# A change to a kernel

A Trainium2 kernel in raw Bass. Each change is traced through the code before it is run; then its result is given, and at the end why.

## The inputs

From the reference program:

~~~python
kernel_name = 'mk_rec_standalone_d1_rec_r8_3c8f42'
~~~

The reference program's inputs, by name, type and shape:

~~~text
r_dense: float32 [2048, 13]
r_sparse_idx: int32 [2048, 26]
L0_rec_emb: float32 [26, 12500, 64]
L0_rec_Wb0: float32 [13, 512]
L0_rec_bb0: float32 [512]
L0_rec_Wb1: float32 [512, 256]
L0_rec_bb1: float32 [256]
L0_rec_Wb2: float32 [256, 64]
L0_rec_bb2: float32 [64]
L0_rec_Wt0: float32 [415, 512]
L0_rec_bt0: float32 [512]
L0_rec_Wt1: float32 [512, 256]
L0_rec_bt1: float32 [256]
L0_rec_Wt2: float32 [256, 1]
L0_rec_bt2: float32 [1]
~~~

## The kernel

This version passes the check below. Parts that the changes do not touch are left out, as marked.

~~~python
from contextlib import ExitStack
import concourse.bass as bass
from concourse import mybir
import numpy as np
ALU = mybir.AluOpType
ACT = mybir.ActivationFunctionType
F32 = mybir.dt.float32
I32 = mybir.dt.int32
U8 = mybir.dt.uint8
P = 128
BATCH = 2048
TABLES = 26
VOCAB = 12500
DIM = 64
DENSE = 13
B0, B1 = 512, 256
T0, T1 = 512, 256
STEP = 2 * P
STEPS = BATCH // STEP
CHUNK = 4 * P
CHUNKS = BATCH // CHUNK
FIRST_CHUNKS = CHUNKS // 2
VECS = TABLES + 1
DSLOT = TABLES
SLOTS = 32
DELTAS = (VECS - 1) // 2
WRAP = VECS + DELTAS
PAIR_TILES = 3
PAIR_ROWS = DELTAS * VECS // PAIR_TILES
D_ROWS = DIM + 1
BOTTOM_LOADS = 7
RUNS = [(t, min(4, TABLES - t)) for t in range(0, TABLES, 4)]
NR = len(RUNS)
FETCHED = TABLES - 1
GATHERED = [min(n, FETCHED - t) for t, n in RUNS]
HEAD = 4
HEAD_COLS = 2 * RUNS[HEAD][0]
STEP_COLS = 2 * FETCHED
ROW_BYTES = 4 * DIM
PARTS = 4
PART = P // PARTS
HALF = 16
def top_row_order():
    order = np.full((PAIR_TILES + 1, P), DIM + DELTAS * VECS + 1, np.int64)
    for delta in range(1, DELTAS + 1):
        for i in range(VECS):
            j = (i + delta) % VECS
            hi, lo = max(i, j), min(i, j)
            tile, row = divmod((delta - 1) * VECS + i, PAIR_ROWS)
            order[tile, row] = DIM + hi * (hi - 1) // 2 + lo
    order[PAIR_TILES, 0:DIM] = np.arange(DIM)
    order[PAIR_TILES, DIM] = DIM + DELTAS * VECS
    return order
def build(nc, x, idx, fetch_idx, emb, wb0, bb0, wb1, bb1, wb2, bb2, wt0, wt1, bt1, wt2, bt2, out):
    emb_rows = emb.rearrange("t v d -> (t v) d")
    emb_bytes = emb.rearrange("t v d -> (t v d)").bitcast(U8)
    with ExitStack() as ctx:
        def sb(name, shape, dt=F32):
            return ctx.enter_context(nc.sbuf_tensor(name, shape, dt))
        def ps(name, shape):
            return ctx.enter_context(nc.psum_tensor(name, shape, F32))
        def sem(name):
            return ctx.enter_context(nc.semaphore(name))
        wb0_sb = sb("wb0_sb", [DENSE, B0])
        wb1_sb = sb("wb1_sb", [P, B0 // P, B1])
        wb2_sb = sb("wb2_sb", [P, B1 // P, DIM])
        wt0_sb = sb("wt0_sb", [P, PAIR_TILES + 1, T0])
        wt1_sb = sb("wt1_sb", [P, T0 // P, T1])
        bb0_sb = sb("bb0_sb", [P, B0 // P])
        bb1_sb = sb("bb1_sb", [P, B1 // P])
        bb2_sb = sb("bb2_sb", [DIM, 1])
        bt1_sb = sb("bt1_sb", [1, T1])
        wt2_sb = sb("wt2_sb", [P, T1])
        bt2_sb = sb("bt2_sb", [P, 1])
        ident = sb("ident", [P, P])
        ones = sb("ones", [P, P])
        idx_raw = sb("idx_raw", [P, STEPS * STEP_COLS], I32)
        idx_neg = sb("idx_neg", [P, STEPS * STEP_COLS], I32)
        idx_base = sb("idx_base", [P, STEPS * STEP_COLS], I32)
        idx_row = sb("idx_row", [P, STEPS * STEP_COLS], I32)
        idx_step = sb("idx_step", [P, STEP_COLS], I32)
        fetch_raw = sb("fetch_raw", [2 * PARTS, STEPS * PART], I32)
        fetch_neg = sb("fetch_neg", [2 * PARTS, STEPS * PART], I32)
# ... lines 84 to 89 left out
        d_t = sb("d_t", [D_ROWS, 2, P])
        rows = sb("rows", [P, TABLES, 2 * DIM])
        vecs_st = sb("vecs_st", [P, P, SLOTS])
        vecs_mv = sb("vecs_mv", [P, P, 2, VECS])
        gram_s = [sb(f"gram_s{u}", [P, WRAP * SLOTS]) for u in range(2)]
        feat = sb("feat", [P, 2, DELTAS * VECS])
        feat_t = sb("feat_t", [PAIR_ROWS, 2, PAIR_TILES, P])
        ht0_t = sb("ht0_t", [P, T0 // P, P])
        ht1_w = sb("ht1_w", [P, T1])
        logits = sb("logits", [P, 2 * STEPS])
        probs = sb("probs", [P, 2 * STEPS])
        ps_turn = [ps(f"ps_turn{b}", [P, 4, P]) for b in range(2)]
        ps_gram = ps("ps_gram", [P, 2, 512])
        ps_feat = [ps(f"ps_feat{u}", [P, 4, P]) for u in range(2)]
# ... lines 104 to 108 left out
        top_loaded = sem("top_loaded")
# ... lines 110 to 114 left out
        idx_done = sem("idx_done")
        head_staged = sem("head_staged")
        rest_staged = sem("rest_staged")
        gathers_begun = sem("gathers_begun")
        rows_landed = [sem(f"rows_landed{r}") for r in range(NR)]
        rows_landed_last = [[sem(f"rows_landed_last{h}_{r}") for r in range(NR)] for h in range(2)]
        rows_turned = sem("rows_turned")
        fetch_idx_loaded = sem("fetch_idx_loaded")
        fetch_done = sem("fetch_done")
        fetch_landed = [[[sem(f"fetch_landed{h}_{side}_{q}") for q in range(PARTS // 2)] for side in range(2)]
# ... lines 125 to 134 left out
        vecs_act = sem("vecs_act")
        vecs_dve = sem("vecs_dve")
        gram_summed = sem("gram_summed")
        gram_turned = sem("gram_turned")
        feat_packed = sem("feat_packed")
        feat_turned = sem("feat_turned")
        feat_moved = sem("feat_moved")
        t0_summed = sem("t0_summed")
# ... lines 143 to 151 left out
        def top_0_blocks(u, side):
            if side == 0:
                return ps_t0[:, 0:2 * P].rearrange("p (m c) -> p m c", m=2)
            return ps_feat[u][:, 0:2, :]
# ... lines 156 to 161 left out
                yield vecs_mv[part, :, h, first:first + n].rearrange("p c t -> p t c"), bank[part, 0:n, :]
        def unit_products(n):
            return ps_gram[:, :, 0:HALF * VECS].rearrange("p b (c v) -> p v b c", v=VECS)[:, 0:n]
        def turned_half(h, r):
            first, n = RUNS[r]
            part = slice(DIM * h, DIM * (h + 1))
            return (vecs_st[part, :, first:first + n].rearrange("p c t -> p t c"),
                    ps_turn[(h * NR + r) % 2][part, 0:n, :])
        def load_places(engine, h, q, i):
            _, places = nc.values_load_multi_w_load_instructions(
                fetch_at[h * PARTS + q:h * PARTS + q + 1, bass.ds(i * PART, PART)], engines=(engine,),
# ... lines 173 to 182 left out
        def _(sp):
            sp.dma_start(idx_raw[:, 0:STEP_COLS], idx[:, 0:STEP_COLS]).then_inc(idx_loaded, 16)
            sp.dma_start(fetch_raw[:, :], fetch_idx).then_inc(fetch_idx_loaded, 16)
            sp.dma_start(idx_raw[:, STEP_COLS:], idx[:, STEP_COLS:]).then_inc(idx_rest_loaded, 16)
            sp.dma_start(wb0_sb[:, :], wb0).then_inc(bottom_loaded, 16)
            sp.dma_start(wb1_sb[:, :, :], wb1.rearrange("(k p) n -> p k n", p=P)).then_inc(bottom_loaded, 16)
            sp.dma_start(wb2_sb[:, :, :], wb2.rearrange("(k p) n -> p k n", p=P)).then_inc(bottom_loaded, 16)
            sp.dma_start(wt0_sb[:, :, :], wt0.rearrange("k p n -> p k n")).then_inc(top_loaded, 16)
            sp.dma_start(wt1_sb[:, :, :], wt1.rearrange("(k p) n -> p k n", p=P)).then_inc(top_loaded, 16)
            sp.wait_ge(fetch_done, 4)
            with sp.Fori(0, STEPS // 2) as k:
                for side in range(2):
                    sp.wait_ge(fetched_moved, k * 2 + (side + 1))
                    for q in range(PARTS):
                        places = load_places(mybir.EngineType.SP, 0, q, k * 2 + side)
                        for j in range(PART):
                            sp.dma_start(landing(side, 0, q * PART + j), emb_bytes[bass.ds(places[j], ROW_BYTES)])\
                                .then_inc(fetch_landed[0][side][q // 2], 16)
            sp.wait_ge(probs_ready, 1)
            sp.dma_start(out.rearrange("(p n) -> p n", p=P), probs[:, :]).then_inc(out_stored, 16)
            sp.wait_ge(out_stored, 16)
        @block.gpsimd
        def _(pool):
            nc.gpsimd.iota(idx_base[:, :], [[0, STEPS], [VOCAB, FETCHED], [0, 2]], base=0,
                           channel_multiplier=0).then_inc(base_ready, 1)
            pool.wait_ge(filled, 1)
            nc.gpsimd.affine_select(out=ident[:, :], in_=ones[:, :], pattern=[[-1, P]], compare_op=ALU.is_equal,
# ... lines 210 to 213 left out
            def begin(i, staged, hi):
                pool.wait_ge(staged, i + 1)
                pool.wait_ge(rows_turned, i * NR + hi)
                pool.sem_inc(gathers_begun, 1)
            def gather(t, h, landed):
                c = 2 * t + h
                nc.gpsimd.indirect_dma_start(
                    rows[:, t, h * DIM:(h + 1) * DIM], None, emb_rows,
                    bass.IndirectOffsetOnAxis(idx_step[:, c:c + 1], 0)).then_inc(landed, 16)
# ... lines 223 to 227 left out
                        for t in range(first, first + GATHERED[r]):
                            for h in range(2):
                                gather(t, h, rows_landed[r])
            for h in range(2):
                for staged, lo, hi in parts:
                    if h == 0:
                        begin(STEPS - 1, staged, hi)
                    for r in range(lo, hi):
                        first = RUNS[r][0]
                        for t in range(first, first + GATHERED[r]):
                            gather(t, h, rows_landed_last[h][r])
        @block.tensor
        def _(pe):
            def bottom_0(c):
                for m in range(B0 // P):
                    nc.tensor.matmul(ps_b0[m], wb0_sb[:, m * P:(m + 1) * P], x_t[:, bass.ds(c * CHUNK, CHUNK)],
                                     start=True, stop=True).then_inc(b0_summed, 1)
            def bottom_12(c, last=False):
                pe.wait_ge(b0_relu, c + 1)
                for m in range(B1 // P):
                    for k in range(B0 // P):
                        summed = nc.tensor.matmul((ps_t0, ps_t1)[m][:, :], wb1_sb[:, k, m * P:(m + 1) * P],
                                                  hb0[:, k, :], start=(k == 0), stop=(k == B0 // P - 1))
                    summed.then_inc(b1_summed, 1)
                if not last:
                    bottom_0(c + 1)
                pe.wait_ge(b1_relu, c + 1)
                for k in range(B1 // P):
                    summed = nc.tensor.matmul(ps_b2, wb2_sb[:, k, :], hb1[:, k, :],
                                              start=(k == 0), stop=(k == B1 // P - 1))
                summed.then_inc(b2_summed, 1)
# ... lines 259 to 265 left out
                for j in range(n):
                    turned = nc.tensor.transpose(ps_turn[r % 2][:, j, :], rows[:, first + j, :], ident[:, :])
                turned.then_inc(rows_turned, 1)
            def turn_last(h, r):
                first, n = RUNS[r]
                k = h * NR + r
                pe.wait_ge(rows_landed_last[h][r], 16 * GATHERED[r])
                if r == NR - 1:
                    pe.wait_ge(fetched_moved, STEPS + 2)
                if k >= 2 and k % 2 == 0:
                    pe.wait_ge(vecs_act, k // 2)
                if k >= 2 and k % 2 == 1:
                    pe.wait_ge(vecs_dve, (STEPS - 1) * NR + k // 2)
                cols = DIM * (h + 1)
                for j in range(n):
                    turned = nc.tensor.transpose(ps_turn[k % 2][0:cols, j, :], rows[:, first + j, 0:cols], ident[:, :])
                turned.then_inc(rows_turned, 1)
            def gram(i, u):
                if u == 0:
                    pe.wait_ge(vecs_dve, (i + 1) * NR)
# ... lines 286 to 296 left out
                summed.then_inc(gram_summed, 1)
            def gram_last(h):
                i = STEPS - 1
                pe.wait_ge(vecs_act, (NR * (h + 1) + 1) // 2)
                pe.wait_ge(vecs_dve, i * NR + NR * (h + 1) // 2)
                if h == 0:
                    pe.wait_ge(d_placed, STEPS)
                else:
                    pe.wait_ge(gram_turned, i * 4 + 2)
                part = slice(DIM * h, DIM * (h + 1))
                for u in range(2):
                    for g in range(HALF):
                        for v in range(4):
                            c = 64 * u + 16 * v + g
                            summed = nc.tensor.matmul(
                                ps_gram[32 * v:32 * v + 32, u, g * VECS:(g + 1) * VECS],
                                vecs_st[part, c, :], vecs_st[part, c, 0:VECS],
                                start=True, stop=True, tile_position=(DIM * h, 32 * v))
                summed.then_inc(gram_summed, 1)
            def turn_feat(i, u):
                pe.wait_ge(feat_packed, i * 2 + u + 1)
                for k in range(PAIR_TILES):
                    turned = nc.tensor.transpose(ps_feat[u][0:PAIR_ROWS, k, :],
                                                 feat[:, u, k * PAIR_ROWS:(k + 1) * PAIR_ROWS], ident[:, :])
                turned.then_inc(feat_turned, 1)
            def top_0_d(i, u, m):
                if m == 0 and u == 0:
                    pe.wait_ge(d_copied, i + 1)
                if m == 0 and u == 1:
                    pe.wait_ge(t0_low, i * 2 + 1)
                nc.tensor.matmul(top_0_blocks(u, m // 2)[:, m % 2, :], wt0_sb[0:D_ROWS, PAIR_TILES, m * P:(m + 1) * P],
                                 d_t[:, u, :], start=True, stop=False)
            def top_0_pairs(i, u, m):
                for k in range(PAIR_TILES):
                    summed = nc.tensor.matmul(top_0_blocks(u, m // 2)[:, m % 2, :],
                                              wt0_sb[0:PAIR_ROWS, k, m * P:(m + 1) * P],
                                              feat_t[:, u, k, :], start=False, stop=(k == PAIR_TILES - 1))
                if m % 2 == 1:
                    summed.then_inc(t0_summed, 1)
            def top_0(i, u, blocks=range(T0 // P), begun=False):
                for m in blocks:
                    if m > 0 or not begun:
                        top_0_d(i, u, m)
                    if m == 0:
                        pe.wait_ge(feat_moved, i * 2 + u + 1)
                    top_0_pairs(i, u, m)
            def top_1_bias(i, u):
                if u == 1:
                    pe.wait_ge(logit_ready, i * 2 + 1)
                nc.tensor.matmul(ps_t1[:, 0:T1], ones[0:1, :], bt1_sb[:, :], start=True, stop=False)
            def top_1_sum(i, u):
                for k in range(T0 // P):
                    if k == 0:
                        pe.wait_ge(t0_low, i * 2 + u + 1)
                    if k == 2:
                        pe.wait_ge(t0_high, i * 2 + u + 1)
                    summed = nc.tensor.matmul(ps_t1[:, 0:T1], ht0_t[:, k, :], wt1_sb[:, k, :],
                                              start=False, stop=(k == T0 // P - 1))
                summed.then_inc(t1_summed, 1)
# ... lines 356 to 358 left out
            def first_step():
                for c in range(FIRST_CHUNKS, CHUNKS):
                    pe.wait_ge(d_ready, c)
                    turn(0, 2 * (c - FIRST_CHUNKS))
                    turn(0, 2 * (c - FIRST_CHUNKS) + 1)
                    bottom_12(c, last=(c == CHUNKS - 1))
                pe.wait_ge(d_ready, CHUNKS)
                for r in range(2 * (CHUNKS - FIRST_CHUNKS), NR):
                    turn(0, r)
                gram(0, 0)
                gram(0, 1)
                turn_feat(0, 0)
                turn_feat(0, 1)
            def land(i, turn_run):
                turn_run(0)
                top_0(i - 1, 0)
                turn_run(1)
                turn_run(2)
                top_1(i - 1, 0)
                top_0(i - 1, 1)
                turn_run(3)
                turn_run(4)
                top_1(i - 1, 1)
                turn_run(5)
                turn_run(6)
# ... lines 384 to 388 left out
                turn_feat(i, 1)
            def last_step():
                i = STEPS - 1
                land(i, lambda r: turn_last(0, r))
                gram_last(0)
                turn_last(1, 0)
                turn_feat(i, 0)
                for r in range(1, NR - 3):
                    turn_last(1, r)
                top_0(i, 0, blocks=range(0, 2))
                turn_last(1, NR - 3)
                top_0(i, 0, blocks=range(2, 4))
                top_1_bias(i, 0)
                turn_last(1, NR - 2)
                top_1_sum(i, 0)
                turn_last(1, NR - 1)
                gram_last(1)
                top_0_d(i, 1, 0)
                top_1_bias(i, 1)
                turn_feat(i, 1)
                top_0(i, 1, begun=True)
                top_1_sum(i, 1)
            pe.wait_ge(bottom_loaded, 16 * BOTTOM_LOADS)
            bottom_0(0)
            with pe.Fori(0, FIRST_CHUNKS) as c:
                bottom_12(c)
            pe.wait_ge(ident_ready, 1)
            first_step()
            pe.wait_ge(top_loaded, 16 * 5)
            with pe.Fori(1, STEPS - 1) as i:
                step(i)
            last_step()
        @block.scalar
        def _(act):
            def place_d_last():
                for h in range(2):
                    placed = nc.scalar.activation(vecs_st[DIM * h:DIM * (h + 1), :, DSLOT],
                                                  d_all[:, bass.ds((STEPS - 1) * STEP + h * P, P)], ACT.Copy)
                placed.then_inc(d_placed, 1)
            def spread_last(h, r):
                act.wait_ge(rows_turned, (STEPS + h) * NR + r + 1)
                nc.scalar.activation(*turned_half(h, r), ACT.Copy).then_inc(vecs_act, 1)
            def copy_d_last():
                d = d_all[:, bass.ds((STEPS - 1) * STEP, STEP)]
                for h in range(2):
                    copied = nc.scalar.activation(
                        d_t[0:DIM, h, :].rearrange("d (v u g) -> d v u g", v=4, u=2),
                        d[:, h * P:(h + 1) * P].rearrange("d (u v g) -> d v u g", u=2, v=4), ACT.Copy)
                copied.then_inc(d_copied, 1)
            def pack(i, u):
                act.wait_ge(gram_turned, i * 4 + 2 * u + 2)
                nc.scalar.activation(*unrolled_pairs(u), ACT.Copy).then_inc(feat_packed, 1)
            def move_feat(i, u):
                act.wait_ge(feat_turned, i * 2 + u + 1)
                nc.scalar.activation(feat_t[:, u, :, :], ps_feat[u][0:PAIR_ROWS, 0:PAIR_TILES, :],
                                     ACT.Copy).then_inc(feat_moved, 1)
            def relu_top(i, u):
                act.wait_ge(t0_summed, i * 4 + 2 * u + 1)
                nc.scalar.activation(ht0_t[:, 0:2, :], top_0_blocks(u, 0), ACT.Relu).then_inc(t0_low, 1)
            def last_step():
                i = STEPS - 1
                spread_last(0, 0)
                place_d_last()
                relu_top(i - 1, 0)
                spread_last(0, 2)
                relu_top(i - 1, 1)
                spread_last(0, 4)
                copy_d_last()
                spread_last(0, 6)
                pack(i, 0)
                move_feat(i, 0)
                spread_last(1, 1)
                spread_last(1, 3)
                relu_top(i, 0)
                spread_last(1, 5)
                pack(i, 1)
                move_feat(i, 1)
                relu_top(i, 1)
            act.dma_start(x_t[:, :], x).then_inc(bottom_loaded, 16)
            act.dma_start(bb0_sb[:, :], bb0).then_inc(bottom_loaded, 16)
            act.dma_start(bb1_sb[:, :], bb1).then_inc(bottom_loaded, 16)
# ... lines 470 to 484 left out
            act.wait_ge(d_ready, CHUNKS)
            act.wait_ge(pads_ready, 3)
            last_step()
            act.wait_ge(top_loaded, 16 * 5)
            act.wait_ge(logit_ready, 2 * STEPS)
            act.wait_ge(table_ready, 1)
            nc.scalar.activation(probs[:, :], logits[:, :], ACT.Sigmoid, bias=bt2_sb[:, 0:1]).then_inc(probs_ready, 1)
        @block.vector
        def _(dve):
# ... lines 494 to 498 left out
            def bottom_0(c):
                for m in range(B0 // P):
                    dve.wait_ge(b0_summed, c * 4 + m + 1)
                    moved = nc.vector.tensor_scalar(hb0[:, m, :], ps_b0[m], bb0_sb[:, m:m + 1], 0.0, ALU.add, ALU.max)
                moved.then_inc(b0_relu, 1)
            def bottom_12(c, last=False):
                for m in range(B1 // P):
                    dve.wait_ge(b1_summed, c * 2 + m + 1)
                    moved = nc.vector.tensor_scalar(hb1[:, m, :], (ps_t0, ps_t1)[m][:, :], bb1_sb[:, m:m + 1], 0.0,
                                                    ALU.add, ALU.max)
                moved.then_inc(b1_relu, 1)
                if not last:
                    bottom_0(c + 1)
                dve.wait_ge(b2_summed, c + 1)
                nc.vector.tensor_scalar(d_all[:, bass.ds(c * CHUNK, CHUNK)], ps_b2, bb2_sb[:, 0:1], 0.0,
                                        ALU.add, ALU.max).then_inc(d_ready, 1)
# ... lines 515 to 533 left out
                for to, source in turned_rows(r):
                    moved = nc.vector.tensor_copy(to, source)
                moved.then_inc(vecs_dve, 1)
            def spread_last(h, r):
                dve.wait_ge(rows_turned, (STEPS + h) * NR + r + 1)
                nc.vector.tensor_copy(*turned_half(h, r)).then_inc(vecs_dve, 1)
            def turn_gram(i, u):
                dve.wait_ge(gram_summed, i * 2 + u + 1)
                nc.vector.transpose(gram_s[u][:, 0:VECS * SLOTS], unit_products(VECS)).then_inc(gram_turned, 1)
                nc.vector.transpose(gram_s[u][:, VECS * SLOTS:WRAP * SLOTS], unit_products(DELTAS))\
                    .then_inc(gram_turned, 1)
            def pack(i, u):
                dve.wait_ge(gram_turned, i * 4 + 2 * u + 2)
                nc.vector.tensor_copy(*unrolled_pairs(u)).then_inc(feat_packed, 1)
            def move_feat(i, u):
                dve.wait_ge(feat_turned, i * 2 + u + 1)
                nc.vector.tensor_copy(feat_t[:, u, :, :], ps_feat[u][0:PAIR_ROWS, 0:PAIR_TILES, :])\
                    .then_inc(feat_moved, 1)
# ... lines 552 to 554 left out
            def relu_high(i, u):
                dve.wait_ge(t0_summed, i * 4 + 2 * u + 2)
                nc.vector.tensor_scalar(ht0_t[:, 2:4, :], top_0_blocks(u, 1), 0.0, None, ALU.max).then_inc(t0_high, 1)
            def logit(i, u):
                dve.wait_ge(t1_summed, i * 2 + u + 1)
                nc.vector.scalar_tensor_tensor(out=ht1_w[:, :], in0=ps_t1[:, 0:T1], scalar=0.0, in1=wt2_sb[:, :],
                                               op0=ALU.max, op1=ALU.mult,
                                               accum_out=logits[:, bass.ds(i * 2 + u, 1)]).then_inc(logit_ready, 1)
# ... lines 563 to 573 left out
            def first_step():
                dve.wait_ge(d_ready, FIRST_CHUNKS)
                spread(0, 0)
                spread(0, 1)
                place_d(0)
                copy_d(0)
                stage_head(0)
                for c in range(FIRST_CHUNKS, CHUNKS):
                    bottom_12(c, last=(c == CHUNKS - 1))
                    spread(0, 2 * (c - FIRST_CHUNKS) + 2)
                    spread(0, 2 * (c - FIRST_CHUNKS) + 3)
                move_fetched(0, 0, 1)
                stage_rest(0)
                spread(0, NR - 1)
                products(0)
# ... lines 589 to 607 left out
                products(i)
            def last_step():
                i = STEPS - 1
                spread_last(0, 1)
                relu_high(i - 1, 0)
                logit(i - 1, 0)
                spread_last(0, 3)
                relu_high(i - 1, 1)
                logit(i - 1, 1)
                move_fetched(i, i % 2, STEPS // 2)
                spread_last(0, 5)
                turn_gram(i, 0)
                spread_last(1, 0)
                spread_last(1, 2)
                spread_last(1, 4)
                relu_high(i, 0)
                spread_last(1, 6)
                logit(i, 0)
                turn_gram(i, 1)
                relu_high(i, 1)
                logit(i, 1)
            nc.vector.memset(ones[:, :], 1.0).then_inc(filled, 1)
            for n, (lo, hi) in enumerate(((0, STEP_COLS), (STEP_COLS, STEPS * STEP_COLS))):
                raw, neg = idx_raw[:, lo:hi], idx_neg[:, lo:hi]
                dve.wait_ge((idx_loaded, idx_rest_loaded)[n], 16)
                nc.vector.tensor_scalar(neg, raw, 0, VOCAB, ALU.is_lt, ALU.mult).then_inc(idx_done, 1)
                dve.wait_ge(idx_done, n * 3 + 1)
                nc.vector.scalar_tensor_tensor(out=raw, in0=raw, scalar=VOCAB - 1, in1=neg,
                                               op0=ALU.min, op1=ALU.add).then_inc(idx_done, 1)
                dve.wait_ge(idx_done, n * 3 + 2)
                if n == 0:
                    dve.wait_ge(base_ready, 1)
                    for to, staged, a, b in ((idx_step, head_staged, 0, HEAD_COLS), (idx_step, rest_staged, HEAD_COLS, hi)):
                        nc.vector.scalar_tensor_tensor(out=to[:, a:b], in0=raw[:, a:b], scalar=0, in1=idx_base[:, a:b],
# ... lines 642 to 659 left out
            bottom_0(0)
            with dve.Fori(0, FIRST_CHUNKS) as c:
                bottom_12(c)
            dve.wait_ge(top_loaded, 16 * 5)
            dve.wait_ge(pads_ready, 3)
            first_step()
            dve.wait_ge(d_ready, CHUNKS)
# ... lines 667 to 670 left out
def kernel(**inputs):
    import concourse.bacc as bacc
    from concourse.bass_utils import run_bass_kernel_spmd as run
    def get(name):
        return np.ascontiguousarray(inputs[name])
    wt0_rows = np.concatenate([get("L0_rec_Wt0"), get("L0_rec_bt0").reshape(1, T0),
                               np.zeros((1, T0), np.float32)])
    def by_step(a, axes, last_axes):
        most = a.reshape(4, 16, 2, STEPS, 2, -1).transpose(axes)
        last = a.reshape(4, 2, 16, STEPS, 2, -1).transpose(last_axes)
        at = axes.index(3)
        return np.concatenate([most.take(range(STEPS - 1), at), last.take([STEPS - 1], at)], at)
    idx = by_step(get("r_sparse_idx"), (4, 0, 1, 3, 5, 2), (1, 0, 2, 3, 5, 4)).reshape(P, STEPS, TABLES, 2)
    arrays = {
        "x": by_step(get("r_dense"), (5, 3, 2, 4, 0, 1), (5, 3, 4, 1, 0, 2)).reshape(DENSE, BATCH),
        "idx": np.ascontiguousarray(idx[:, :, 0:FETCHED, :]).reshape(P, STEPS * STEP_COLS),
        "fetch_idx": np.ascontiguousarray(idx[:, :, FETCHED, :].reshape(PARTS, PART, STEPS, 2).transpose(3, 0, 2, 1))
                       .reshape(2 * PARTS, STEPS * PART),
        "emb": get("L0_rec_emb"),
# ... lines 690 to 693 left out
        "wb2": get("L0_rec_Wb2"),
        "bb2": get("L0_rec_bb2").reshape(DIM, 1),
        "wt0": wt0_rows[top_row_order()],
        "wt1": get("L0_rec_Wt1"),
        "bt1": get("L0_rec_bt1").reshape(1, T1),
        "wt2": get("L0_rec_Wt2").reshape(T1),
        "bt2": get("L0_rec_bt2").reshape(1),
    }
    nc = bacc.Bacc("TRN2", target_bir_lowering=False, num_devices=1)
    args = [nc.dram_tensor("in_" + name, a.shape, mybir.dt.from_np(a.dtype), kind="ExternalInput").ap()
            for name, a in arrays.items()]
    out = nc.dram_tensor("out_0", (BATCH,), F32, kind="ExternalOutput").ap()
# ... lines 706 to 709 left out
~~~

## The check

Each version is built for the chip and then run in the instruction-level simulator with its race detector on. The run must end, and the outputs must be finite and agree with the reference within bounds. A version can fail by a data race, a semaphore race, a deadlock, NaN or inf, wrong values, a read of memory that it has not written, or a refusal by the build. The simulator fills memory that was never written with NaN and refuses most reads of bytes that still belong to an earlier tile.

## Change 1, to the kernel above

~~~diff
--- before.py
+++ after.py
@@ -40,6 +40,14 @@
 PARTS = 4
 PART = P // PARTS
 HALF = 16
+LATE = 4 * HEAD
+LATE_N = 8
+LATE_TILES = LATE_N // 4
+QUARTERS = 4
+LATE_RUNS = [(q, 0, LATE_TILES) for q in range(QUARTERS - 1)] + [(QUARTERS - 1, k, 1) for k in range(LATE_TILES)]
+LAST_RUNS = [(0, r) for r in range(NR)] + [(1, NR - 1)] + [(1, r) for r in range(HEAD)]
+LAST_NR = len(LAST_RUNS)
+IDX_COLS = STEPS * STEP_COLS + QUARTERS * LATE_TILES
 def top_row_order():
     order = np.full((PAIR_TILES + 1, P), DIM + DELTAS * VECS + 1, np.int64)
     for delta in range(1, DELTAS + 1):
@@ -51,7 +59,17 @@
     order[PAIR_TILES, 0:DIM] = np.arange(DIM)
     order[PAIR_TILES, DIM] = DIM + DELTAS * VECS
     return order
-def build(nc, x, idx, fetch_idx, emb, wb0, bb0, wb1, bb1, wb2, bb2, wt0, wt1, bt1, wt2, bt2, out):
+def late_row_order():
+    order = np.full((LATE_TILES, P), DIM + DELTAS * VECS + 1, np.int64)
+    for k in range(LATE_TILES):
+        for jj in range(4):
+            j = LATE + 4 * k + jj
+            for i in range(VECS):
+                if i < j or i >= LATE + LATE_N:
+                    hi, lo = max(i, j), min(i, j)
+                    order[k, 32 * jj + i] = DIM + hi * (hi - 1) // 2 + lo
+    return order
+def build(nc, x, idx, fetch_idx, emb, wb0, bb0, wb1, bb1, wb2, bb2, wt0, wt0_late, wt1, bt1, wt2, bt2, out):
     emb_rows = emb.rearrange("t v d -> (t v) d")
     emb_bytes = emb.rearrange("t v d -> (t v d)").bitcast(U8)
     with ExitStack() as ctx:
@@ -65,6 +83,7 @@
         wb1_sb = sb("wb1_sb", [P, B0 // P, B1])
         wb2_sb = sb("wb2_sb", [P, B1 // P, DIM])
         wt0_sb = sb("wt0_sb", [P, PAIR_TILES + 1, T0])
+        wt0_late_sb = sb("wt0_late_sb", [P, LATE_TILES, T0])
         wt1_sb = sb("wt1_sb", [P, T0 // P, T1])
         bb0_sb = sb("bb0_sb", [P, B0 // P])
         bb1_sb = sb("bb1_sb", [P, B1 // P])
@@ -74,10 +93,10 @@
         bt2_sb = sb("bt2_sb", [P, 1])
         ident = sb("ident", [P, P])
         ones = sb("ones", [P, P])
-        idx_raw = sb("idx_raw", [P, STEPS * STEP_COLS], I32)
-        idx_neg = sb("idx_neg", [P, STEPS * STEP_COLS], I32)
-        idx_base = sb("idx_base", [P, STEPS * STEP_COLS], I32)
-        idx_row = sb("idx_row", [P, STEPS * STEP_COLS], I32)
+        idx_raw = sb("idx_raw", [P, IDX_COLS], I32)
+        idx_neg = sb("idx_neg", [P, IDX_COLS], I32)
+        idx_base = sb("idx_base", [P, IDX_COLS], I32)
+        idx_row = sb("idx_row", [P, IDX_COLS], I32)
         idx_step = sb("idx_step", [P, STEP_COLS], I32)
         fetch_raw = sb("fetch_raw", [2 * PARTS, STEPS * PART], I32)
         fetch_neg = sb("fetch_neg", [2 * PARTS, STEPS * PART], I32)
@@ -94,6 +113,8 @@
         gram_s = [sb(f"gram_s{u}", [P, WRAP * SLOTS]) for u in range(2)]
         feat = sb("feat", [P, 2, DELTAS * VECS])
         feat_t = sb("feat_t", [PAIR_ROWS, 2, PAIR_TILES, P])
+        late_s = sb("late_s", [P, LATE_TILES, P])
+        late_t = sb("late_t", [P, LATE_TILES, P])
         ht0_t = sb("ht0_t", [P, T0 // P, P])
         ht1_w = sb("ht1_w", [P, T1])
         logits = sb("logits", [P, 2 * STEPS])
@@ -118,6 +139,14 @@
         gathers_begun = sem("gathers_begun")
         rows_landed = [sem(f"rows_landed{r}") for r in range(NR)]
         rows_landed_last = [[sem(f"rows_landed_last{h}_{r}") for r in range(NR)] for h in range(2)]
+        late_landed = [sem(f"late_landed{n}") for n in range(len(LATE_RUNS))]
+        late_base_ready = sem("late_base_ready")
+        late_cleared = sem("late_cleared")
+        late_summed = sem("late_summed")
+        late_stood = sem("late_stood")
+        late_turned = sem("late_turned")
+        late_low = sem("late_low")
+        late_high = sem("late_high")
         rows_turned = sem("rows_turned")
         fetch_idx_loaded = sem("fetch_idx_loaded")
         fetch_done = sem("fetch_done")
@@ -162,11 +191,22 @@
                 yield vecs_mv[part, :, h, first:first + n].rearrange("p c t -> p t c"), bank[part, 0:n, :]
         def unit_products(n):
             return ps_gram[:, :, 0:HALF * VECS].rearrange("p b (c v) -> p v b c", v=VECS)[:, 0:n]
-        def turned_half(h, r):
+        def turned_half(k):
+            h, r = LAST_RUNS[k]
             first, n = RUNS[r]
             part = slice(DIM * h, DIM * (h + 1))
-            return (vecs_st[part, :, first:first + n].rearrange("p c t -> p t c"),
-                    ps_turn[(h * NR + r) % 2][part, 0:n, :])
+            return vecs_st[part, :, first:first + n].rearrange("p c t -> p t c"), ps_turn[k % 2][part, 0:n, :]
+        late_blocks = [ps_feat[0][:, 0, :], ps_turn[1][:, 0, :]]
+        def late_rows(q, k):
+            return rows[:, LATE + LATE_TILES * q + k, :]
+        def turned_late(l):
+            q, tile, n = LATE_RUNS[l]
+            u, g = q // 2, 8 * (q % 2)
+            to = vecs_st[DIM:2 * DIM, :, LATE + 4 * tile:LATE + 4 * (tile + n)]
+            to = to.rearrange("p (u v g) (n t) -> p n u g t v", u=2, v=4, t=4)
+            return [(to[:, j, u, g:g + 8].rearrange("p g t v -> p t v g"),
+                     ps_turn[(LAST_NR + l) % 2][DIM:2 * DIM, j, :].rearrange("p (t v g) -> p t v g", t=4, v=4))
+                    for j in range(n)]
         def load_places(engine, h, q, i):
             _, places = nc.values_load_multi_w_load_instructions(
                 fetch_at[h * PARTS + q:h * PARTS + q + 1, bass.ds(i * PART, PART)], engines=(engine,),
@@ -188,6 +228,7 @@
             sp.dma_start(wb1_sb[:, :, :], wb1.rearrange("(k p) n -> p k n", p=P)).then_inc(bottom_loaded, 16)
             sp.dma_start(wb2_sb[:, :, :], wb2.rearrange("(k p) n -> p k n", p=P)).then_inc(bottom_loaded, 16)
             sp.dma_start(wt0_sb[:, :, :], wt0.rearrange("k p n -> p k n")).then_inc(top_loaded, 16)
+            sp.dma_start(wt0_late_sb[:, :, :], wt0_late.rearrange("k p n -> p k n")).then_inc(top_loaded, 16)
             sp.dma_start(wt1_sb[:, :, :], wt1.rearrange("(k p) n -> p k n", p=P)).then_inc(top_loaded, 16)
             sp.wait_ge(fetch_done, 4)
             with sp.Fori(0, STEPS // 2) as k:
@@ -203,7 +244,7 @@
             sp.wait_ge(out_stored, 16)
         @block.gpsimd
         def _(pool):
-            nc.gpsimd.iota(idx_base[:, :], [[0, STEPS], [VOCAB, FETCHED], [0, 2]], base=0,
+            nc.gpsimd.iota(idx_base[:, 0:STEPS * STEP_COLS], [[0, STEPS], [VOCAB, FETCHED], [0, 2]], base=0,
                            channel_multiplier=0).then_inc(base_ready, 1)
             pool.wait_ge(filled, 1)
             nc.gpsimd.affine_select(out=ident[:, :], in_=ones[:, :], pattern=[[-1, P]], compare_op=ALU.is_equal,
@@ -228,14 +269,22 @@
                         for t in range(first, first + GATHERED[r]):
                             for h in range(2):
                                 gather(t, h, rows_landed[r])
-            for h in range(2):
-                for staged, lo, hi in parts:
-                    if h == 0:
-                        begin(STEPS - 1, staged, hi)
-                    for r in range(lo, hi):
-                        first = RUNS[r][0]
-                        for t in range(first, first + GATHERED[r]):
-                            gather(t, h, rows_landed_last[h][r])
+            for staged, lo, hi in parts:
+                begin(STEPS - 1, staged, hi)
+                for r in range(lo, hi):
+                    first = RUNS[r][0]
+                    for t in range(first, first + GATHERED[r]):
+                        gather(t, 0, rows_landed_last[0][r])
+            for h, r in LAST_RUNS[NR:]:
+                first = RUNS[r][0]
+                for t in range(first, first + GATHERED[r]):
+                    gather(t, h, rows_landed_last[h][r])
+            pool.wait_ge(idx_done, 6)
+            for l, (q, tile, n) in enumerate(LATE_RUNS):
+                for k in range(tile, tile + n):
+                    c = STEPS * STEP_COLS + k * QUARTERS + q
+                    nc.gpsimd.indirect_dma_start(late_rows(q, k)[:, DIM:], None, emb_rows,
+                                                 bass.IndirectOffsetOnAxis(idx_row[:, c:c + 1], 0)).then_inc(late_landed[l], 16)
         @block.tensor
         def _(pe):
             def bottom_0(c):
@@ -266,9 +315,9 @@
                 for j in range(n):
                     turned = nc.tensor.transpose(ps_turn[r % 2][:, j, :], rows[:, first + j, :], ident[:, :])
                 turned.then_inc(rows_turned, 1)
-            def turn_last(h, r):
+            def turn_last(k):
+                h, r = LAST_RUNS[k]
                 first, n = RUNS[r]
-                k = h * NR + r
                 pe.wait_ge(rows_landed_last[h][r], 16 * GATHERED[r])
                 if r == NR - 1:
                     pe.wait_ge(fetched_moved, STEPS + 2)
@@ -279,6 +328,17 @@
                 cols = DIM * (h + 1)
                 for j in range(n):
                     turned = nc.tensor.transpose(ps_turn[k % 2][0:cols, j, :], rows[:, first + j, 0:cols], ident[:, :])
+                turned.then_inc(rows_turned, 1)
+            def turn_late(l):
+                q, tile, n = LATE_RUNS[l]
+                k = LAST_NR + l
+                pe.wait_ge(late_landed[l], 16 * n)
+                if k % 2 == 0:
+                    pe.wait_ge(vecs_act, k // 2)
+                else:
+                    pe.wait_ge(vecs_dve, (STEPS - 1) * NR + k // 2)
+                for j in range(n):
+                    turned = nc.tensor.transpose(ps_turn[k % 2][:, j, :], late_rows(q, tile + j), ident[:, :])
                 turned.then_inc(rows_turned, 1)
             def gram(i, u):
                 if u == 0:
@@ -297,11 +357,13 @@
                 summed.then_inc(gram_summed, 1)
             def gram_last(h):
                 i = STEPS - 1
-                pe.wait_ge(vecs_act, (NR * (h + 1) + 1) // 2)
-                pe.wait_ge(vecs_dve, i * NR + NR * (h + 1) // 2)
+                done = (NR, LAST_NR)[h]
+                pe.wait_ge(vecs_act, (done + 1) // 2)
+                pe.wait_ge(vecs_dve, i * NR + done // 2)
                 if h == 0:
                     pe.wait_ge(d_placed, STEPS)
                 else:
+                    pe.wait_ge(late_cleared, 1)
                     pe.wait_ge(gram_turned, i * 4 + 2)
                 part = slice(DIM * h, DIM * (h + 1))
                 for u in range(2):
@@ -313,30 +375,61 @@
                                 vecs_st[part, c, :], vecs_st[part, c, 0:VECS],
                                 start=True, stop=True, tile_position=(DIM * h, 32 * v))
                 summed.then_inc(gram_summed, 1)
+            def gram_late(q):
+                if q == 0:
+                    pe.wait_ge(gram_turned, STEPS * 4)
+                done = LAST_NR + (q + 1 if q < QUARTERS - 1 else len(LATE_RUNS))
+                pe.wait_ge(vecs_act, (done + 1) // 2)
+                pe.wait_ge(vecs_dve, (STEPS - 1) * NR + done // 2)
+                part = slice(DIM, 2 * DIM)
+                u = q // 2
+                for g in range(8 * (q % 2), 8 * (q % 2) + 8):
+                    for v in range(4):
+                        c = 64 * u + 16 * v + g
+                        summed = nc.tensor.matmul(
+                            ps_gram[32 * v:32 * v + 32, u, g * LATE_N:(g + 1) * LATE_N],
+                            vecs_st[part, c, :], vecs_st[part, c, LATE:LATE + LATE_N],
+                            start=True, stop=True, tile_position=(DIM, 32 * v))
+                summed.then_inc(late_summed, 1)
+            def turn_late_feat():
+                pe.wait_ge(late_stood, 1)
+                for k in range(LATE_TILES):
+                    turned = nc.tensor.transpose(late_blocks[k], late_s[:, k, :], ident[:, :])
+                turned.then_inc(late_turned, 1)
+            def top_0_late(m):
+                if m == 0:
+                    pe.wait_ge(late_low, 1)
+                for k in range(LATE_TILES):
+                    if m == 0 and k == 1:
+                        pe.wait_ge(late_high, 1)
+                    summed = nc.tensor.matmul(top_0_blocks(1, m // 2)[:, m % 2, :],
+                                              wt0_late_sb[:, k, m * P:(m + 1) * P],
+                                              late_t[:, k, :], start=False, stop=(m % 2 == 1 and k == LATE_TILES - 1))
+                if m % 2 == 1:
+                    summed.then_inc(t0_summed, 1)
             def turn_feat(i, u):
                 pe.wait_ge(feat_packed, i * 2 + u + 1)
                 for k in range(PAIR_TILES):
                     turned = nc.tensor.transpose(ps_feat[u][0:PAIR_ROWS, k, :],
                                                  feat[:, u, k * PAIR_ROWS:(k + 1) * PAIR_ROWS], ident[:, :])
                 turned.then_inc(feat_turned, 1)
-            def top_0_d(i, u, m):
+            def top_0_d(i, u, m, shared=False):
                 if m == 0 and u == 0:
                     pe.wait_ge(d_copied, i + 1)
                 if m == 0 and u == 1:
                     pe.wait_ge(t0_low, i * 2 + 1)
                 nc.tensor.matmul(top_0_blocks(u, m // 2)[:, m % 2, :], wt0_sb[0:D_ROWS, PAIR_TILES, m * P:(m + 1) * P],
-                                 d_t[:, u, :], start=True, stop=False)
-            def top_0_pairs(i, u, m):
+                                 d_t[:, u, :], start=(not shared or m % 2 == 0), stop=False)
+            def top_0_pairs(i, u, m, closed=True):
                 for k in range(PAIR_TILES):
                     summed = nc.tensor.matmul(top_0_blocks(u, m // 2)[:, m % 2, :],
                                               wt0_sb[0:PAIR_ROWS, k, m * P:(m + 1) * P],
-                                              feat_t[:, u, k, :], start=False, stop=(k == PAIR_TILES - 1))
-                if m % 2 == 1:
+                                              feat_t[:, u, k, :], start=False, stop=(closed and k == PAIR_TILES - 1))
+                if closed and m % 2 == 1:
                     summed.then_inc(t0_summed, 1)
-            def top_0(i, u, blocks=range(T0 // P), begun=False):
+            def top_0(i, u, blocks=range(T0 // P)):
                 for m in blocks:
-                    if m > 0 or not begun:
-                        top_0_d(i, u, m)
+                    top_0_d(i, u, m)
                     if m == 0:
                         pe.wait_ge(feat_moved, i * 2 + u + 1)
                     top_0_pairs(i, u, m)
@@ -389,24 +482,42 @@
                 turn_feat(i, 1)
             def last_step():
                 i = STEPS - 1
-                land(i, lambda r: turn_last(0, r))
+                land(i, turn_last)
                 gram_last(0)
-                turn_last(1, 0)
+                turn_last(7)
+                turn_last(8)
                 turn_feat(i, 0)
-                for r in range(1, NR - 3):
-                    turn_last(1, r)
                 top_0(i, 0, blocks=range(0, 2))
-                turn_last(1, NR - 3)
+                turn_last(9)
                 top_0(i, 0, blocks=range(2, 4))
                 top_1_bias(i, 0)
-                turn_last(1, NR - 2)
+                turn_last(10)
                 top_1_sum(i, 0)
-                turn_last(1, NR - 1)
+                top_0_d(i, 1, 0, shared=True)
+                top_0_d(i, 1, 1, shared=True)
+                turn_last(11)
                 gram_last(1)
-                top_0_d(i, 1, 0)
+                turn_late(0)
+                turn_late(1)
+                turn_feat(i, 1)
+                gram_late(0)
+                gram_late(1)
+                turn_late(2)
+                pe.wait_ge(feat_moved, STEPS * 2)
+                top_0_pairs(i, 1, 0, closed=False)
+                top_0_pairs(i, 1, 1, closed=False)
+                turn_late(3)
+                gram_late(2)
+                turn_late(4)
+                top_0_d(i, 1, 2, shared=True)
+                top_0_pairs(i, 1, 2, closed=False)
+                gram_late(3)
+                top_0_d(i, 1, 3, shared=True)
+                top_0_pairs(i, 1, 3, closed=False)
                 top_1_bias(i, 1)
-                turn_feat(i, 1)
-                top_0(i, 1, begun=True)
+                turn_late_feat()
+                for m in range(T0 // P):
+                    top_0_late(m)
                 top_1_sum(i, 1)
             pe.wait_ge(bottom_loaded, 16 * BOTTOM_LOADS)
             bottom_0(0)
@@ -414,7 +525,7 @@
                 bottom_12(c)
             pe.wait_ge(ident_ready, 1)
             first_step()
-            pe.wait_ge(top_loaded, 16 * 5)
+            pe.wait_ge(top_loaded, 16 * 6)
             with pe.Fori(1, STEPS - 1) as i:
                 step(i)
             last_step()
@@ -425,9 +536,17 @@
                     placed = nc.scalar.activation(vecs_st[DIM * h:DIM * (h + 1), :, DSLOT],
                                                   d_all[:, bass.ds((STEPS - 1) * STEP + h * P, P)], ACT.Copy)
                 placed.then_inc(d_placed, 1)
-            def spread_last(h, r):
-                act.wait_ge(rows_turned, (STEPS + h) * NR + r + 1)
-                nc.scalar.activation(*turned_half(h, r), ACT.Copy).then_inc(vecs_act, 1)
+            def spread_last(k):
+                act.wait_ge(rows_turned, STEPS * NR + k + 1)
+                nc.scalar.activation(*turned_half(k), ACT.Copy).then_inc(vecs_act, 1)
+            def spread_late(l):
+                act.wait_ge(rows_turned, STEPS * NR + LAST_NR + l + 1)
+                for to, source in turned_late(l):
+                    moved = nc.scalar.activation(to, source, ACT.Copy)
+                moved.then_inc(vecs_act, 1)
+            def move_late():
+                act.wait_ge(late_turned, 1)
+                nc.scalar.activation(late_t[:, 0, :], late_blocks[0], ACT.Copy).then_inc(late_low, 1)
             def copy_d_last():
                 d = d_all[:, bass.ds((STEPS - 1) * STEP, STEP)]
                 for h in range(2):
@@ -447,22 +566,25 @@
                 nc.scalar.activation(ht0_t[:, 0:2, :], top_0_blocks(u, 0), ACT.Relu).then_inc(t0_low, 1)
             def last_step():
                 i = STEPS - 1
-                spread_last(0, 0)
+                spread_last(0)
                 place_d_last()
                 relu_top(i - 1, 0)
-                spread_last(0, 2)
+                spread_last(2)
                 relu_top(i - 1, 1)
-                spread_last(0, 4)
+                spread_last(4)
                 copy_d_last()
-                spread_last(0, 6)
+                spread_last(6)
                 pack(i, 0)
                 move_feat(i, 0)
-                spread_last(1, 1)
-                spread_last(1, 3)
+                spread_last(8)
                 relu_top(i, 0)
-                spread_last(1, 5)
+                spread_last(10)
+                spread_late(0)
                 pack(i, 1)
                 move_feat(i, 1)
+                spread_late(2)
+                spread_late(4)
+                move_late()
                 relu_top(i, 1)
             act.dma_start(x_t[:, :], x).then_inc(bottom_loaded, 16)
             act.dma_start(bb0_sb[:, :], bb0).then_inc(bottom_loaded, 16)
@@ -485,7 +607,7 @@
             act.wait_ge(d_ready, CHUNKS)
             act.wait_ge(pads_ready, 3)
             last_step()
-            act.wait_ge(top_loaded, 16 * 5)
+            act.wait_ge(top_loaded, 16 * 6)
             act.wait_ge(logit_ready, 2 * STEPS)
             act.wait_ge(table_ready, 1)
             nc.scalar.activation(probs[:, :], logits[:, :], ACT.Sigmoid, bias=bt2_sb[:, 0:1]).then_inc(probs_ready, 1)
@@ -534,9 +656,24 @@
                 for to, source in turned_rows(r):
                     moved = nc.vector.tensor_copy(to, source)
                 moved.then_inc(vecs_dve, 1)
-            def spread_last(h, r):
-                dve.wait_ge(rows_turned, (STEPS + h) * NR + r + 1)
-                nc.vector.tensor_copy(*turned_half(h, r)).then_inc(vecs_dve, 1)
+            def spread_last(k):
+                dve.wait_ge(rows_turned, STEPS * NR + k + 1)
+                nc.vector.tensor_copy(*turned_half(k)).then_inc(vecs_dve, 1)
+            def clear_late():
+                dve.wait_ge(gram_summed, (STEPS - 1) * 2)
+                nc.vector.memset(vecs_st[DIM:2 * DIM, :, LATE:LATE + LATE_N], 0.0).then_inc(late_cleared, 1)
+            def spread_late(l):
+                dve.wait_ge(rows_turned, STEPS * NR + LAST_NR + l + 1)
+                for to, source in turned_late(l):
+                    moved = nc.vector.tensor_copy(to, source)
+                moved.then_inc(vecs_dve, 1)
+            def stand_late():
+                dve.wait_ge(late_summed, QUARTERS)
+                products = ps_gram[:, :, 0:HALF * LATE_N].rearrange("p b (c v) -> p v b c", v=LATE_N)
+                nc.vector.transpose(late_s[:, :, :].rearrange("p k c -> p (k c)"), products).then_inc(late_stood, 1)
+            def move_late():
+                dve.wait_ge(late_turned, 1)
+                nc.vector.tensor_copy(late_t[:, 1, :], late_blocks[1]).then_inc(late_high, 1)
             def turn_gram(i, u):
                 dve.wait_ge(gram_summed, i * 2 + u + 1)
                 nc.vector.transpose(gram_s[u][:, 0:VECS * SLOTS], unit_products(VECS)).then_inc(gram_turned, 1)
@@ -608,26 +745,35 @@
                 products(i)
             def last_step():
                 i = STEPS - 1
-                spread_last(0, 1)
+                spread_last(1)
                 relu_high(i - 1, 0)
                 logit(i - 1, 0)
-                spread_last(0, 3)
+                clear_late()
+                spread_last(3)
                 relu_high(i - 1, 1)
                 logit(i - 1, 1)
                 move_fetched(i, i % 2, STEPS // 2)
-                spread_last(0, 5)
+                spread_last(5)
                 turn_gram(i, 0)
-                spread_last(1, 0)
-                spread_last(1, 2)
-                spread_last(1, 4)
+                spread_last(7)
+                spread_last(9)
                 relu_high(i, 0)
-                spread_last(1, 6)
                 logit(i, 0)
+                spread_last(11)
                 turn_gram(i, 1)
+                spread_late(1)
+                spread_late(3)
+                stand_late()
+                move_late()
                 relu_high(i, 1)
                 logit(i, 1)
             nc.vector.memset(ones[:, :], 1.0).then_inc(filled, 1)
-            for n, (lo, hi) in enumerate(((0, STEP_COLS), (STEP_COLS, STEPS * STEP_COLS))):
+            for jj in range(4):
+                for k in range(LATE_TILES):
+                    c = STEPS * STEP_COLS + k * QUARTERS
+                    nc.vector.memset(idx_base[32 * jj:32 * (jj + 1), c:c + QUARTERS], (LATE + 4 * k + jj) * VOCAB)\
+                        .then_inc(late_base_ready, 1)
+            for n, (lo, hi) in enumerate(((0, STEP_COLS), (STEP_COLS, IDX_COLS))):
                 raw, neg = idx_raw[:, lo:hi], idx_neg[:, lo:hi]
                 dve.wait_ge((idx_loaded, idx_rest_loaded)[n], 16)
                 nc.vector.tensor_scalar(neg, raw, 0, VOCAB, ALU.is_lt, ALU.mult).then_inc(idx_done, 1)
@@ -635,6 +781,8 @@
                 nc.vector.scalar_tensor_tensor(out=raw, in0=raw, scalar=VOCAB - 1, in1=neg,
                                                op0=ALU.min, op1=ALU.add).then_inc(idx_done, 1)
                 dve.wait_ge(idx_done, n * 3 + 2)
+                if n == 1:
+                    dve.wait_ge(late_base_ready, 4 * LATE_TILES)
                 if n == 0:
                     dve.wait_ge(base_ready, 1)
                     for to, staged, a, b in ((idx_step, head_staged, 0, HEAD_COLS), (idx_step, rest_staged, HEAD_COLS, hi)):
@@ -660,7 +808,7 @@
             bottom_0(0)
             with dve.Fori(0, FIRST_CHUNKS) as c:
                 bottom_12(c)
-            dve.wait_ge(top_loaded, 16 * 5)
+            dve.wait_ge(top_loaded, 16 * 6)
             dve.wait_ge(pads_ready, 3)
             first_step()
             dve.wait_ge(d_ready, CHUNKS)
@@ -681,9 +829,11 @@
         at = axes.index(3)
         return np.concatenate([most.take(range(STEPS - 1), at), last.take([STEPS - 1], at)], at)
     idx = by_step(get("r_sparse_idx"), (4, 0, 1, 3, 5, 2), (1, 0, 2, 3, 5, 4)).reshape(P, STEPS, TABLES, 2)
+    late_idx = idx[:, STEPS - 1, LATE:LATE + LATE_N, 1].reshape(2, 4, 2, 8, LATE_TILES, 4)
+    late_idx = late_idx.transpose(5, 1, 3, 4, 0, 2).reshape(P, QUARTERS * LATE_TILES)
     arrays = {
         "x": by_step(get("r_dense"), (5, 3, 2, 4, 0, 1), (5, 3, 4, 1, 0, 2)).reshape(DENSE, BATCH),
-        "idx": np.ascontiguousarray(idx[:, :, 0:FETCHED, :]).reshape(P, STEPS * STEP_COLS),
+        "idx": np.concatenate([np.ascontiguousarray(idx[:, :, 0:FETCHED, :]).reshape(P, STEPS * STEP_COLS), late_idx], 1),
         "fetch_idx": np.ascontiguousarray(idx[:, :, FETCHED, :].reshape(PARTS, PART, STEPS, 2).transpose(3, 0, 2, 1))
                        .reshape(2 * PARTS, STEPS * PART),
         "emb": get("L0_rec_emb"),
@@ -694,6 +844,7 @@
         "wb2": get("L0_rec_Wb2"),
         "bb2": get("L0_rec_bb2").reshape(DIM, 1),
         "wt0": wt0_rows[top_row_order()],
+        "wt0_late": wt0_rows[late_row_order()],
         "wt1": get("L0_rec_Wt1"),
         "bt1": get("L0_rec_bt1").reshape(1, T1),
         "wt2": get("L0_rec_Wt2").reshape(T1),
~~~

### Trace

1. Hunks in order.
- Constants: LATE=16, LATE_N=8, LATE_TILES=2, LATE_RUNS = (0,0,2),(1,0,2),(2,0,2),(3,0,1),(3,1,1); LAST_RUNS = seven h=0 runs, (1,6), (1,0..3); LAST_NR=12; IDX_COLS=408.
- late_row_order and wt0_late: weight rows for pairs touching tables 16..23.
- New SBUF: wt0_late_sb, late_s, late_t; the idx tensors grow by 8 columns; 12 new semaphores.
- turned_half(k), late_blocks (ps_feat[0], ps_turn[1]), late_rows, turned_late.
- SP: a sixth top_loaded DMA. Pool: iota narrowed, last gathers reordered, 8 late gathers into rows[:,16..23,64:].
- PE: turn_last(k), turn_late, gram_late, turn_late_feat, top_0_late, shared start flags, new last_step.
- ACT and DVE: spread_late, move_late, clear_late, stand_late, idx_base memsets, top_loaded 96.
- Host: late_idx.

2. Counts. h=0 runs are k=0..6, h=1 runs k=7..11, late runs k=12..16. Even k goes to ACT, odd k to DVE, bank ps_turn[k%2]. The constant `STEPS * NR + k + 1` is 57 for k=0, while seven full steps give 49. The old line `(STEPS + h) * NR + r + 1` is also 57 at h=0, r=0, and `begin` waits `i * NR + hi`, which is 7 at i=0 with hi=7, so a primed offset of 7 fits both. The old index h*NR+r and the new k are both the turn ordinal. vecs_act after k=12,14,16 is 7,8,9; vecs_dve after k=11,13,15 is 49+6,7,8.
- gram_last(1): done=12, waits 6 and 55.
- gram_late(0): done=13, waits 7 and 55.
- gram_late(1): waits 7 and 56.
- gram_late(2): done=15, waits 8 and 56.
- gram_late(3): done=17, waits 9 and 57.
Each equals the copy it needs. top_loaded had 5 DMAs, now 6, and all three waits read 96.

3. Deadlock in the tail? PE: gram_last(1), turn_late(0), turn_late(1), turn_feat(i,1). turn_late(0) needs vecs_act 6 (spread_last(10)); turn_late(1) needs spread_last(11). ACT runs spread_late(0), then pack(i,1), which needs gram_turned 32 from DVE turn_gram(i,1), which needs only gram_summed 16. gram_late(1) needs DVE spread_late(1), whose turn is already issued. feat_moved 16 comes from move_feat(i,1). turn_late(3) needs 56, turn_late(4) needs vecs_act 8. top_1_bias(i,1) needs logit_ready 15, issued before spread_last(11). Earlier, `top_0_d(i,1,0)` needs t0_low 15 from relu_top(i,0), behind spread_last(8), whose turn precedes top_0(i,0). No cycle appears.

4. Do late gathers overwrite rows still being read? They write rows[:,16..23,64:128]. The last full-width reader is step 6's `turn`, covered by `begin` waiting rows_turned 49+hi with hi=7 (parts is left out). `turn_last` for h=0 reads only 0:64. turn_late reads full width, including columns 0:64 from the h=0 gathers, for which PE waited at k=4,5. idx_row columns 400..407: Pool waits `idx_done, 6`; the n=1 third operation is left out. idx_base there is written by the eight memsets and read after `late_base_ready` 8. Those memsets start at partitions 0/32/64/96, int32, largest value 23·12500=287500, below 2^24. The iota no longer touches those columns.

5. clear_late writes vecs_st[64:128,:,16:24] after gram_summed 14, the last of step 6's grams. Step 6's writes to those slots were waited on by those grams. gram_last(0) reads partitions 0:64 only. gram_last(1) waits late_cleared. spread_late(0) overwrites these slots after rows_turned 69, incremented by a transpose issued after gram_last(1); the Trainium skill, PSUM — Partial Sum Buffer, states that matmuls start and complete in program order, so the gram reads are finished. spread_late(1) writes g 8..15 of u=0 while gram_late(0) reads g 0..7: different samples c.

6. ps_gram reuse. gram_late(0) waits gram_turned 32. stand_late waits late_summed 4 and reads columns 0:128 of both banks; q=0..3 write u=0,0,1,1 with g·8 covering 0..127, all 128 partitions. Same row tile 64, different column tiles. The transpose input [128, 8·2·16=256] matches late_s [128,256].

7. ps_feat[0] and ps_turn[1]. `turn_late_feat` writes ps_feat[0][:,0,:]; its last reader relu_high(i,0) precedes logit(i,0) and stand_late on DVE, and PE also waited t0_high 15 in top_1_sum. ps_turn[1] was last read by spread_late(3), waited at 57 in gram_late(3). ACT reads ps_feat[0] and DVE reads ps_turn[1], separate banks. ps_feat[1]: top_0_d(i,1,2) overwrites after `pe.wait_ge(feat_moved, STEPS * 2)`. ps_t0: after t0_low 15. late_t reads wait late_low and late_high at m=0.

8. Shared groups. In ps_t0: d(0) start=True, d(1) start=False into columns 128:256, then pairs and late matmuls accumulate. The same page gives this idiom: the first-issued matmul clears the bank's bits, later groups in disjoint columns overwrite on first write. Is ps_t0 cleared in between? No other start targets it unless a left-out tensor aliases its bank; top_1_bias targets ps_t1. In ps_feat[1], turn_feat(i,1) precedes d(2) start=True, which clears the bits the fp32 transposes set; d(3) then overwrites. turn_late_feat goes to other banks. `stop` falls only at m odd, k=1, once per bank. t0_summed reaches 31 at m=1 and 32 at m=3, matching relu_top and relu_high, each reading a finished bank.

9. Values. Gather for (k,q): partition p=(jj,v,g8) holds table 16+4k+jj, matching idx_base `(LATE+4k+jj)*VOCAB`. Host: idx partition axes for the last step are (u,v,16), reshaped (u,v,ghi,g8,k,jj), transposed to (jj,v,g8 | k,u,ghi), so column k·4+q with q=2u+ghi, agreeing with `u, g = q // 2, 8 * (q % 2)`. turned_late reads columns (t,v,g) and writes sample 64u+16v+g, slot 16+4(tile+j)+t. The input columns DIM: land on partitions 64:128. stand_late: input [32v+i, (j,u,g)], each 32-column block one j, gives late_s[32v+16u+g, 32j+i]. Tile k transposed has row 32jj+i for j=4k+jj and column 32v+16u+g, which is d_t's (v u g) order. late_row_order weights i<j or i≥24, so each pair with a late member counts once; i=j, late i>j and pad slots 27..31 take the zero row. Pad slots are finite once pads_ready is met (writer left out). Main features for late pairs are zero through clear_late. Table 25 and run (1,6) keep the `fetched_moved` wait at k=7.

10. Operands and space. The spread_late patterns have three free dimensions (t,v,g) with a PSUM source, as copy_d_last does in rank. SBUF grows by 4096+2048+128=6272 bytes per partition; printed tensors sum to roughly 115 KiB, far below the limit. rows_landed_last[1][4..5] go unused and nothing waits on them.

11. Weighing. No printed line leaves an access unordered, every wait value is reachable, and the layouts agree. The riskiest new accesses are the interleaved accumulation groups in ps_t0 and ps_feat[1], closed by `start=(not shared or m % 2 == 0)` as the only start in each bank, and the spread_late overwrite of vecs_st, closed by the rows_turned wait behind gram_last(1). Residual risk lies in left-out lines and in same-engine ordering. The forecast is a pass.

Verdict before the run: it passes the check (chance of passing: 72 in 100).

### Result

The version passed the check. It also gave the right result on a Trainium2 chip.

## Why change 1 passed

A near version failed with a data race:

~~~text
PsumBankConflict: PSUM bank conflict (core 0): Activation READ(ps_feat0) and the earlier DVE READ(ps_feat0) both use PSUM bank 4, partitions 0-31, and nothing orders them: the earlier instruction is DVE instruction #370 and engine Activation is only synchronized with DVE instructions through #369.
Prior Instruction I-3835 : DVE TensorCopy wait:S[late_turned]>=1 out=[dt.float32@late_t_set+128:[[256, 128], [1, 128]]] in=[dt.float32@ps_feat0_set+128:[[512, 128], [1, 128]]]  update:S[late_high]++1
[cut]
~~~

From that version to this one:

~~~diff
--- before.py
+++ after.py
@@ -197,4 +197,5 @@
             part = slice(DIM * h, DIM * (h + 1))
             return vecs_st[part, :, first:first + n].rearrange("p c t -> p t c"), ps_turn[k % 2][part, 0:n, :]
+        late_blocks = [ps_feat[0][:, 0, :], ps_turn[1][:, 0, :]]
         def late_rows(q, k):
             return rows[:, LATE + LATE_TILES * q + k, :]
@@ -394,5 +395,5 @@
                 pe.wait_ge(late_stood, 1)
                 for k in range(LATE_TILES):
-                    turned = nc.tensor.transpose(ps_feat[0][:, k, :], late_s[:, k, :], ident[:, :])
+                    turned = nc.tensor.transpose(late_blocks[k], late_s[:, k, :], ident[:, :])
                 turned.then_inc(late_turned, 1)
             def top_0_late(m):
@@ -404,5 +405,5 @@
                     summed = nc.tensor.matmul(top_0_blocks(1, m // 2)[:, m % 2, :],
                                               wt0_late_sb[:, k, m * P:(m + 1) * P],
-                                              late_t[:, k, :], start=False, stop=(k == LATE_TILES - 1))
+                                              late_t[:, k, :], start=False, stop=(m % 2 == 1 and k == LATE_TILES - 1))
                 if m % 2 == 1:
                     summed.then_inc(t0_summed, 1)
@@ -546,5 +547,5 @@
             def move_late():
                 act.wait_ge(late_turned, 1)
-                nc.scalar.activation(late_t[:, 0, :], ps_feat[0][:, 0, :], ACT.Copy).then_inc(late_low, 1)
+                nc.scalar.activation(late_t[:, 0, :], late_blocks[0], ACT.Copy).then_inc(late_low, 1)
             def copy_d_last():
                 d = d_all[:, bass.ds((STEPS - 1) * STEP, STEP)]
@@ -673,5 +674,5 @@
             def move_late():
                 dve.wait_ge(late_turned, 1)
-                nc.vector.tensor_copy(late_t[:, 1, :], ps_feat[0][:, 1, :]).then_inc(late_high, 1)
+                nc.vector.tensor_copy(late_t[:, 1, :], late_blocks[1]).then_inc(late_high, 1)
             def turn_gram(i, u):
                 dve.wait_ge(gram_summed, i * 2 + u + 1)
~~~

The two `move_late` copies are released by the same `late_turned` wait, ACT filling `late_t[:, 0, :]` and DVE filling `late_t[:, 1, :]`, with nothing ordering one after the other. What keeps this right is `late_blocks = [ps_feat[0][:, 0, :], ps_turn[1][:, 0, :]]`: each engine reads a different PSUM tensor, each 4·128 fp32 = 2 KiB, one bank.

The near version read `ps_feat[0][:, 0, :]` on ACT and `ps_feat[0][:, 1, :]` on DVE. The message names that pair: the prior instruction I-3835 is the DVE copy from `ps_feat0_set+128` that updates `late_high`, and the Activation read of ps_feat0 in bank 4 is synchronized only through DVE #369, one short of #370.

The rule comes from the Trainium skill, PSUM — Partial Sum Buffer, and agrees with the message: two engines on one bank and quadrant collide even when both read and the columns are disjoint.

The borrowed `ps_turn[1]` is free: its last reader, DVE `spread_late(3)`, is waited for at vecs_dve 49+8=57 in `gram_late(3)`, before `turn_late_feat`. ACT's read of `ps_feat[0]` follows DVE's `relu_high(i, 0)` through `late_stood` and `late_turned`. The near version on a chip: not run.

The trace in hindsight. The forecast was right. Step 7 covered the pair that the message names: "ACT reads ps_feat[0] and DVE reads ps_turn[1], separate banks", though step 11 ranked other accesses as riskier. The "12 new semaphores" of step 1 is right, as five `late_landed` plus seven others make 12.

Steps resting on left-out lines: step 2 (the primed offset of 7), step 4 (`parts`, the third `idx_done` increment), step 8 (possible aliasing of `ps_t0`), step 9 (pad writer). Step 10's 115 KiB was an estimate over a partial list. The simulator pass and the right result on the chip settle these doubts for the tested inputs, the shared `start` groups included.

To carry over. When a PSUM evacuation is split between ScalarE and VectorE behind one shared wait, check that the two sources lie in different banks (or quadrants); disjoint columns of one bank still collide, reads included. If a bank is borrowed for this, find the wait that covers its last reader.
